# A change to a kernel

A Trainium2 kernel in Tile. Each change is traced through the code before it is run; then its result is given, and at the end why.

## The inputs

From the reference program:

~~~python
kernel_name = 'mk_pixart_seq_d1_seqx_r4_5fe24f'
~~~

The reference program's inputs, by name, type and shape:

~~~text
x: float32 [16, 256, 256]
cond_1024: float32 [16, 256]
ctx_1024: float32 [16, 256, 256]
L0_xcond_W_mod: float32 [256, 1536]
L0_xcond_b_mod: float32 [1536]
L0_xcond_W_qkv: float32 [256, 768]
L0_xcond_b_qkv: float32 [768]
L0_xcond_W_proj: float32 [256, 256]
L0_xcond_b_proj: float32 [256]
L0_xcond_W_qc: float32 [256, 256]
L0_xcond_b_qc: float32 [256]
L0_xcond_W_kvc: float32 [256, 512]
L0_xcond_b_kvc: float32 [512]
L0_xcond_W_cproj: float32 [256, 256]
L0_xcond_b_cproj: float32 [256]
L0_xcond_W_mlp1: float32 [256, 1024]
L0_xcond_b_mlp1: float32 [1024]
L0_xcond_W_mlp2: float32 [1024, 256]
L0_xcond_b_mlp2: float32 [256]
~~~

## The kernel

This version passes the check below.

~~~python
from collections import defaultdict
from contextlib import ExitStack
import concourse.bass as bass
import concourse.tile as tile
from concourse import mybir
from concourse.masks import make_identity
from concourse._compat import with_exitstack
F32 = mybir.dt.float32
F32R = mybir.dt.float32r
AF = mybir.ActivationFunctionType
ALU = mybir.AluOpType
AX = mybir.AxisListType
P = 128
EPS = 1e-6
@with_exitstack
def pixart_block(
    ctx: ExitStack,
    tc: tile.TileContext,
    x, cond, ctxt,
    W_mod, b_mod, W_qkv, W_proj, b_proj, W_qc, W_kvc,
    W_cproj, b_cproj, W_mlp1, W_mlp2, b_mlp2, bias_rows,
    out,
):
    nc = tc.nc
    B, N, H = x.shape
    NH = 16
    HD = H // NH
    SCALE = HD ** -0.5
    NT = N // P
    KC = H // P
    MLP = W_mlp1.shape[1]
    NF = MLP // P
    class InOrder:
        def __init__(self, eng, on):
            self.eng, self.on = eng, on
        def __getattr__(self, op):
            f = getattr(self.eng, op)
            def issue(*a, **k):
                i = f(*a, **k)
                return tc.keep_in_program_order(i) if self.on else i
            return issue
    E_ = {'L0': -16, 'L1': 1, 'S0': -7, 'A0': 0, 'T0': 1, 'H': (7, 11, 14, 15), 'S1': 5, 'A1': 7, 'L2': 9, 'T1': 9, 'S2': 32, 'AP': 23, 'DV': (0, 1), 'HP': (0, 0), 'BZ': {}, 'AV': {1: [(1, 3)], 5: [(0, 0)], 9: [(0, 1)], 13: [(0, 2)]}, 'W1P': [(-4, 4), (-4, 14), (-3, 7), (-3, 8), (-3, 12), (-3, 13), (-3, 15), (-2, 1), (-2, 11)], 'W2P': [(-2, 3), (-2, 5), (-2, 11), (-2, 13), (-1, 1), (-1, 3), (0, 0)], 'XP': 1, 'IL': 1, 'MF': 0, 'SH': 4, 'RAMP': 1, 'HA': 3, 'MP': 16, 'W': (7, 1, 0, 0), 'PRE': 'z0q first L0a L0b L0d z1kp z0k ld2 L1a first first T0t ld3 L1b z1qp first T0h T0l first one0 K0a z2kp z2qp rest K0b K0x0 L1d K0y0p L2a L2b first K0l K0l0 Q0a Q0b T1a Q0l Q0x0 Q0l0 Q0y0p Q0y1p T1b K0l1 Q0l1 K0y1p V0a K0x1p V0b K1a K1b K1p Q0x1 Q1a L2d s0.0 T2a s0.1 K1s Q1b T2p s0.4 s0.9 V1a s0.5 Q1p s0.3 V1b s0.6 K2a s0.7 s0.8 first s0.2 Q1s Q2a s0.12 m0.0 s0.13 one2 K2b s0.14 one1 Q2b s0.15 s0.11 rest s1.1', 'SL0': {0: 'Q2p s0.10', 1: 'V2a s1.0 K2p s1.4', 3: 's1.2 m0.1 s1.5', 5: 's1.7 s1.3', 7: 'rest', 8: 's1.6 s1.8 Q2s', 10: 'rest K2s s1.9 V2b', 11: 's1.10 s1.12', 12: 'm1.0 s1.11', 13: 's1.14', 15: 's1.15 s1.13'}, 'SL1': {0: 'rest', 3: 'rest', 8: 'rest', 12: 'rest'}}
    PE = InOrder(nc.tensor, True)
    ACT, DVE, POOL, SP = (InOrder(e, True) for e in (nc.scalar, nc.vector, nc.gpsimd, nc.sync))
    const = ctx.enter_context(tc.tile_pool(name="const", bufs=1))
    work = ctx.enter_context(tc.tile_pool(name="work", bufs=2))
    dram = ctx.enter_context(tc.tile_pool(name="dram", bufs=2, space=bass.MemoryType.DRAM))
    psum = ctx.enter_context(tc.tile_pool(name="psum", bufs=2, space=bass.MemoryType.PSUM))
    def ps_gen(name):
        return psum.tile([P, 512], F32, tag="gen", name=name, bufs=3)
    wz = const.tile([P, P], F32, name="wz")
    DVE.memset(wz, 0.0)
    ident = const.tile([P, P], F32, name="ident")
    make_identity(nc, ident)
    mhalf = const.tile([P, 2], F32, name="mhalf")
    POOL.memset(mhalf, -0.5)
    big = [const.tile([P, 2, 8, N], F32R, name=f"big{i}") for i in range(3)]
    vts = [const.tile([P, NT, NH, 32], F32, name=f"v{i}") for i in range(3)]
    wself = const.tile([P, 16, H], F32R, name="wself")
    ones = const.tile([8, N], F32, name="ones")
    DVE.memset(ones, 1.0)
    BMOD, BQKV, BQC, BKVC, BM1 = 0, 12, 18, 20, 24
    ct_ = work.tile([B, 2, H], F32, tag="qkh", name="c_sb", bufs=3)
    c_sb, th = ct_[:, 0], ct_[:, 1]
    SP.dma_start(c_sb, cond)
    X = {}
    def tok(ap, b):
        return ap[b].rearrange("(t p) h -> p t h", p=P)
    def load_x(b):
        X[b] = work.tile([P, NT, H], F32, tag="x", name=f"x_{b}", bufs=4)
        SP.dma_start(X[b], tok(x, b))
    load_x(0)
    brow = const.tile([32, P], F32, name="brow")
    SP.dma_start(brow, bias_rows)
    def stage(w_ap, c0, name, tag="pt", bufs=10):
        t = work.tile([P, KC, H], F32, tag=tag, name=name, bufs=bufs)
        SP.dma_start(t, w_ap[:, c0:c0 + H].rearrange("(k p) c -> p k c", p=P))
        return t
    def split(hi, lo, src, eng=POOL, hp=0):
        (DVE, POOL, ACT)[E_['HP'][hp]].tensor_copy(hi, src) if E_['HP'][hp] < 2 else ACT.copy(hi, src)
        eng.tensor_tensor(lo, src, hi, ALU.subtract)
    def wtile(name, c):
        return [const.tile([P, KC, c], F32R, name=f"{name}{s}") for s in ("h", "l")]
    Wq, Wk, Wv, Wp = [[wself[:, 4 * i:4 * i + 2], wself[:, 4 * i + 2:4 * i + 4]] for i in range(4)]
    Wqc = wtile("wqc", H)
    Wkc, Wvc, Wcp = wtile("wkc", H), wtile("wvc", H), wtile("wcp", H)
    cpT = const.tile([P, 12, B], F32, name="cpT")
    bqkv = const.tile([P, 6, B], F32, name="bqkv")
    sc1 = const.tile([P, 2, 2, B], F32, name="sc1")
    bT = const.tile([P, 32], F32, name="bT")
    sT = const.tile([P, KC, B], F32, name="sT")
    cb = const.tile([P, H], F32, name="cb")
    gd = dram.tile([B, 4, H], F32, name="gd", bufs=1)
    cd = dram.tile([1, H], F32, name="cd", bufs=1)
    def cols(dst, src, rhs, bias, name):
        pst = ps_gen(f"ps_{name}")
        n = 0
        for w in src:
            for t in range(w.shape[2] // P):
                for k in range(KC):
                    PE.matmul(pst[:, n * B:(n + 1) * B], w[:, k, t * P:(t + 1) * P], rhs[:, k],
                              start=(k == 0), stop=(k == KC - 1))
                n += 1
        DVE.tensor_tensor(dst, pst[:, :n * B].rearrange("p (n b) -> p n b", b=B),
                          bias.unsqueeze(2).to_broadcast([P, n, B]), ALU.add)
    def cols_wide(dst, w, lhs, bias, name):
        row = work.tile([B, H], F32, tag="xg", name=f"row_{name}")
        pst = ps_gen(f"ps_{name}")
        for k in range(KC):
            PE.matmul(pst[:B, :H], lhs[:, k], w[:, k], start=(k == 0), stop=(k == KC - 1))
        ACT.copy(row, pst[:B, :H])
        yield
        pst = ps_gen(f"psc_{name}")
        for n in range(KC):
            PE.transpose(pst[:, n * B:(n + 1) * B], row[:, n * P:(n + 1) * P], ident[:B, :B])
        DVE.tensor_tensor(dst, pst[:, :KC * B].rearrange("p (n b) -> p n b", b=B),
                          bias.unsqueeze(2).to_broadcast([P, KC, B]), ALU.add)
    def busy(n):
        if n == 0:
            return
        pst = psum.tile([P, 2, N], F32, tag="o", name="ps_warm", bufs=1)
        for _ in range(n):
            PE.matmul(pst[:, 0, :P], wz, wz, start=True, stop=True)
    def setup_first():
        wm = {c: stage(W_mod, c * H, f"wmod{c}") for c in (1, 0)}
        wk, wq = stage(W_qkv, H, "wk_f"), stage(W_qkv, 0, "wq_f")
        load_x(1)
        wv = stage(W_qkv, 2 * H, "wv_f")
        dummy = const.tile([P, 2], F32, name="dummy")
        ACT.activation(dummy, mhalf, AF.Tanh)
        ACT.activation(th, c_sb, AF.Tanh, scale=0.5)
        DVE.scalar_tensor_tensor(th, th, 1.0, c_sb, ALU.add, ALU.mult)
        DVE.tensor_scalar(th, th, 0.5, None, ALU.mult)
        for v in vts:
            POOL.memset(v[:, :, :, HD:], 1.0)
        yield
        busy(E_['W'][0])
        pst = ps_gen("ps_silu")
        for k in range(KC):
            PE.transpose(pst[:, k * B:(k + 1) * B], th[:, k * P:(k + 1) * P], ident[:B, :B])
        ACT.copy(sT.rearrange("p k b -> p (k b)"), pst[:, :KC * B])
        pst = ps_gen("ps_brow")
        PE.transpose(pst[:, :32], brow, ident[:32, :32])
        ACT.copy(bT, pst[:, :32])
        busy(E_['W'][1])
        ACT.copy(Wk[0], wk)
        POOL.tensor_tensor(Wk[1], wk, Wk[0], ALU.subtract)
        scale = cols_wide(cpT[:, 2:4], wm[1], sT, bT[:, BMOD + 2:BMOD + 4], "scale")
        shift = cols_wide(cpT[:, 0:2], wm[0], sT, bT[:, BMOD:BMOD + 2], "shift")
        next(scale)
        ACT.copy(Wq[0], wq)
        POOL.tensor_tensor(Wq[1], wq, Wq[0], ALU.subtract)
        next(shift)
        busy(E_['W'][2])
        yield
        next(scale, None)
        DVE.tensor_scalar(sc1[:, 0], cpT[:, 2:4], 1.0, None, ALU.add)
        yield
        next(shift, None)
        busy(E_['W'][3])
        yield
        cols(bqkv[:, 2:4], [wk], cpT, bT[:, BQKV + 2:BQKV + 4], "bk")
        yield
        cols(bqkv[:, 0:2], [wq], cpT, bT[:, BQKV:BQKV + 2], "bq")
        ACT.copy(Wv[0], wv)
        DVE.tensor_tensor(Wv[1], wv, Wv[0], ALU.subtract)
        yield
        cols(bqkv[:, 4:6], [wv], cpT, bT[:, BQKV + 4:BQKV + 6], "bv")
    def setup_rest():
        gA, bb = [work.tile([B, 2, H], F32, tag="pt", name=n, bufs=10) for n in ("gA", "bb")]
        bc = const.tile([1, H], F32, name="bc")
        wg, wp = stage(W_mod, 2 * H, "wga", "g", 4), stage(W_proj, 0, "wp_f", "g", 4)
        wkc, wqc = stage(W_kvc, 0, "wkc_f", "g", 4), stage(W_qc, 0, "wqc_f", "g", 4)
        wvc, wcp = stage(W_kvc, H, "wvc_f", "x1", 4), stage(W_cproj, 0, "wcp_f", "x1", 4)
        SP.dma_start(bb[:, 0], b_mod[2 * H:3 * H].partition_broadcast(B))
        SP.dma_start(bb[:, 1], b_proj.partition_broadcast(B))
        SP.dma_start(bc, b_cproj.partition_broadcast(1))
        yield
        pst = ps_gen("ps_ga")
        for k in range(KC):
            PE.matmul(pst[:B, :H], sT[:, k], wg[:, k], start=(k == 0), stop=(k == KC - 1))
        DVE.tensor_tensor(gA[:, 0], pst[:B, :H], bb[:, 0], ALU.add)
        yield
        pst = ps_gen("ps_pb")
        for k in range(KC):
            PE.matmul(pst[:B, :H], bqkv[:, 4 + k], wp[:, k], start=(k == 0), stop=(k == KC - 1))
        DVE.tensor_tensor(gA[:, 1], pst[:B, :H], bb[:, 1], ALU.add)
        DVE.tensor_tensor(gA[:, 1], gA[:, 1], gA[:, 0], ALU.mult)
        SP.dma_start(gd[:, 0:2], gA)
        yield
        split(Wp[0], Wp[1], wp)
        yield
        split(Wkc[0], Wkc[1], wkc)
        yield
        split(Wqc[0], Wqc[1], wqc)
        yield
        split(Wvc[0], Wvc[1], wvc)
        yield
        pst = ps_gen("ps_cb")
        for k in range(KC):
            PE.matmul(pst[:1, :H], bT[:, BKVC + 2 + k:BKVC + 3 + k], wcp[:, k],
                      start=(k == 0), stop=(k == KC - 1))
        DVE.tensor_tensor(bc, pst[:1, :H], bc, ALU.add)
        SP.dma_start(cd, bc)
        SP.dma_start(cb, cd[0].partition_broadcast(P))
        split(Wcp[0], Wcp[1], wcp)
    class Box:
        pass
    def layernorm(src, name):
        o = Box()
        def stats():
            o.st = work.tile([P, NT, 6], F32, tag="bnst", name=f"st_{name}")
            for t in range(NT):
                DVE.bn_stats(o.st[:, t], src()[:, t])
        def rstd():
            o.mv = work.tile([P, NT, 2], F32, tag="bnmv", name=f"mv_{name}")
            for t in range(NT):
                DVE.bn_aggr(o.mv[:, t], o.st[:, t])
            o.rs = work.tile([P, NT], F32, tag="rstd", name=f"rs_{name}")
            DVE.tensor_scalar(o.rs, o.mv[:, :, 1], EPS, None, ALU.add)
            POOL.tensor_tensor(o.rs, o.rs, mhalf, ALU.pow)
        def apply(eng="act"):
            o.xn = work.tile([P, NT, H], F32, tag="xn", name=f"xn_{name}")
            if eng == "act":
                nb = work.tile([P, NT], F32, tag="nb", name=f"nb_{name}")
                DVE.scalar_tensor_tensor(nb, o.mv[:, :, 0], -1.0, o.rs, ALU.mult, ALU.mult)
            for t in range(NT):
                if eng == "act":
                    ACT.activation(o.xn[:, t], src()[:, t], AF.Identity, bias=nb[:, t:t + 1],
                                   scale=o.rs[:, t:t + 1])
                else:
                    DVE.tensor_scalar(o.xn[:, t], src()[:, t], o.mv[:, t, 0:1], o.rs[:, t:t + 1],
                                      ALU.subtract, ALU.mult)
        o.steps = [stats, rstd, apply]
        return o
    def transposed(src, name, scale=None):
        o = Box()
        def turn():
            o.ps = ps_gen(f"psT_{name}")
            for f in range(KC):
                for t in range(NT):
                    PE.transpose(o.ps[:, f * N + t * P:f * N + (t + 1) * P],
                                 src()[:, t, f * P:(f + 1) * P], ident)
        def high():
            hi = work.tile([P, KC, N], F32R, tag="xTh", name=f"xTh_{name}")
            lo = work.tile([P, KC, N], F32R, tag="xTl", name=f"xTl_{name}")
            o.xT = (hi, lo)
            if scale is None:
                ACT.copy(hi.rearrange("p k n -> p (k n)"), o.ps)
            else:
                for f in range(KC):
                    ACT.activation(hi[:, f], o.ps[:, f * N:(f + 1) * N], AF.Identity, scale=scale[f])
        def low():
            hi, lo = o.xT
            if scale is None:
                DVE.tensor_tensor(lo.rearrange("p k n -> p (k n)"), o.ps,
                                  hi.rearrange("p k n -> p (k n)"), ALU.subtract)
            else:
                for f in range(KC):
                    DVE.scalar_tensor_tensor(lo[:, f], o.ps[:, f * N:(f + 1) * N], scale[f],
                                             hi[:, f], ALU.mult, ALU.subtract)
        def low_pool():
            hi, lo = o.xT
            y = work.tile([P, KC, N], F32, tag="A", name=f"y_{name}")
            for f in range(KC):
                ACT.activation(y[:, f], o.ps[:, f * N:(f + 1) * N], AF.Identity, scale=scale[f])
            POOL.tensor_tensor(lo, y, hi, ALU.subtract)
        o.parts = [turn, high, low]
        o.low_pool = low_pool
        o.steps = [lambda: (turn(), high()), low]
        return o
    def mm3(dst, W, f, xT):
        n = 0
        for k in range(KC):
            for a, b in ((W[0], xT[0]), (W[0], xT[1]), (W[1], xT[0])):
                PE.matmul(dst, a[:, k, f * P:(f + 1) * P], b[:, k],
                          start=(n == 0), stop=(n == 3 * KC - 1))
                n += 1
    def mm3_tok(dst, xT, t, W, kn=KC, start=True, stop=True):
        n = 0
        for k in range(kn):
            for a, b in ((xT[0], W[0]), (xT[0], W[1]), (xT[1], W[0])):
                PE.matmul(dst, a[:, k, t * P:(t + 1) * P], b[:, k],
                          start=(start and n == 0), stop=(stop and n == 3 * kn - 1))
                n += 1
    def to_stack(W, src, bias, dst, which, name):
        o = Box()
        lo_row = (2, 1)[which]
        def first():
            o.ps = ps_gen(f"ps_{name}")
            mm3(o.ps[:, 0:N], W, 0, src.xT)
        def second():
            mm3(o.ps[:, N:], W, 1, src.xT)
            o.hi = work.tile([P, KC, N], F32R, tag="qkh", name=f"h_{name}", bufs=3)
            for f in range(KC):
                ACT.activation(o.hi[:, f], o.ps[:, f * N:(f + 1) * N], AF.Identity, bias=bias[f])
        def low():
            o.lo = work.tile([P, KC, N], F32R, tag="qkl", name=f"l_{name}", bufs=3)
            for f in range(KC):
                DVE.scalar_tensor_tensor(o.lo[:, f], o.ps[:, f * N:(f + 1) * N], bias[f], o.hi[:, f],
                                         ALU.add, ALU.subtract)
        def low_pool():
            o.lo = work.tile([P, KC, N], F32R, tag="qkl", name=f"l_{name}", bufs=3)
            y = work.tile([P, KC, N], F32, tag="A", name=f"y_{name}")
            for f in range(KC):
                ACT.activation(y[:, f], o.ps[:, f * N:(f + 1) * N], AF.Identity, bias=bias[f])
            POOL.tensor_tensor(o.lo, y, o.hi, ALU.subtract)
        def send(f, part, q=SP):
            row = f * 64 + ((0, 3 - lo_row)[part] if part < 2 else lo_row)
            q.dma_start(dst[row:row + 4 * HD - 3:4].bitcast(F32), (o.hi if part < 2 else o.lo)[:, f].bitcast(F32))
        def send_all():
            for part in range(3):
                for f in range(KC):
                    send(f, part)
        o.send = send
        o.parts = [first, second, low]
        o.low_pool = low_pool
        o.steps = [first, second, lambda: (low(), send_all())]
        return o
    def to_v(W, src, vt, name):
        o = Box()
        def first():
            o.ps = ps_gen(f"psv_{name}")
            mm3_tok(o.ps[:, 0:H], src.xT, 0, W)
        def second():
            mm3_tok(o.ps[:, H:], src.xT, 1, W)
            ACT.copy(vt[:, :, :, 0:HD], o.ps.rearrange("p (t h i) -> p t h i", t=NT, h=NH))
        o.steps = [first, second]
        return o
    X1 = {}
    G = {}
    X2d = dram.tile([B, N, H], F32, name="x2d", bufs=1)
    def load(u):
        if u.kind == "s":
            load_x(u.b)
        else:
            u.ct = work.tile([P, NT, H], F32, tag="c", name=f"c_{u.b}")
            SP.dma_start(u.ct, tok(ctxt, u.b))
    def bc_t(ap):
        return ap.unsqueeze(1).to_broadcast([P, NT, H])
    def build_pre(u):
        b = u.b
        u.mx = None
        if u.kind == "s":
            ln = layernorm(lambda: X[b], f"s{b}")
            u.ln = [ln]
            T = transposed(lambda: ln.xn, f"s{b}", [sc1[:, 0, f, b:b + 1] for f in range(KC)])
            u.T = [T]
            u.K = to_stack(Wk, T, [bqkv[:, 2 + f, b:b + 1] for f in range(KC)], u.k, 1, f"k{b}")
            u.Q = to_stack(Wq, T, [bqkv[:, f, b:b + 1] for f in range(KC)], u.q, 0, f"q{b}")
            u.V = to_v(Wv, T, u.v, f"s{b}")
        else:
            lc = layernorm(lambda: u.ct, f"c{b}")
            lx = layernorm(lambda: X1[b], f"q{b}")
            def plus_cb():
                POOL.tensor_tensor(X1[b], X1[b], bc_t(cb), ALU.add)
            apply = lx.steps[2]
            lx.steps[2] = lambda: (apply(), plus_cb())
            u.ln = [lc, lx]
            Tc = transposed(lambda: lc.xn, f"c{b}")
            Tx = transposed(lambda: lx.xn, f"q{b}")
            u.T = [Tc, Tx]
            u.K = to_stack(Wkc, Tc, [bT[:, BKVC + f:BKVC + f + 1] for f in range(KC)], u.k, 1, f"kc{b}")
            u.Q = to_stack(Wqc, Tx, [bT[:, BQC + f:BQC + f + 1] for f in range(KC)], u.q, 0, f"qc{b}")
            u.V = to_v(Wvc, Tc, u.v, f"c{b}")
    def build_post(u):
        b, name = u.b, f"{u.kind}{u.b}"
        W = Wp if u.kind == "s" else Wcp
        o = Box()
        def begin():
            if u.kind == "c":
                return
            G[b] = work.tile([P, 2, H], F32, tag="g", name=f"g_{b}", bufs=4)
            SP.dma_start(G[b].rearrange("p a h -> p (a h)"),
                         gd[b, 0:2].rearrange("a h -> (a h)").partition_broadcast(P))
            o.xg = work.tile([P, NT, H], F32, tag="xg", name=f"xg_{b}")
            POOL.tensor_tensor(o.xg, X[b], bc_t(G[b][:, 1]), ALU.add)
        def turn(t):
            if t == 0:
                o.A = work.tile([P, NT, H], F32, tag="A", name=f"A_{name}")
            o.ps = ps_gen(f"psA{t}_{name}")
            for g in range(4):
                PE.transpose(o.ps[:, g * P:(g + 1) * P],
                             u.oT[g // 2][:, g % 2, t * P:(t + 1) * P], ident)
        def norm(t):
            pv = o.ps.rearrange("p (a r c) -> p a r c", a=8, r=2)
            rc = work.tile([P, 8, 2, 1], F32, tag="rc", name=f"rc{t}_{name}")
            DVE.reciprocal(rc, pv[:, :, :, HD:HD + 1])
            DVE.tensor_tensor(o.A[:, t].rearrange("p (r a i) -> p a r i", r=2, a=8),
                              pv[:, :, :, 0:HD], rc.to_broadcast([P, 8, 2, HD]), ALU.mult)
        aT = transposed(lambda: o.A, f"a{name}")
        def proj(t):
            if t == 0:
                o.pp = ps_gen(f"psP_{name}")
            mm3_tok(o.pp[:, t * H:(t + 1) * H], aT.xT, t, W)
        def end():
            pv = o.pp.rearrange("p (t h) -> p t h", t=NT)
            t1 = work.tile([P, NT, H], F32, tag="t1", name=f"t1_{name}")
            if u.kind == "s":
                DVE.tensor_tensor(t1, pv, bc_t(G[b][:, 0]), ALU.mult)
                X1[b] = work.tile([P, NT, H], F32, tag="x1", name=f"x1_{b}", bufs=4)
                POOL.tensor_tensor(X1[b], o.xg, t1, ALU.add)
            else:
                DVE.tensor_tensor(t1, pv, X1[b], ALU.add)
                SP.dma_start(tok(X2d, b), t1)
        u.post = [begin, lambda: turn(0), lambda: norm(0), lambda: turn(1), lambda: norm(1),
                  *aT.steps, lambda: proj(0), lambda: proj(1), end]
    def heads(g):
        return [(par, 2 * g + j) for j in range(2) for par in range(2)]
    def s_tile(u, g, par, t):
        pst = psum.tile([P, 512], F32, tag="s", name=f"s_{u.n}_{g}{par}{t}")
        for j in range(2):
            PE.matmul(pst[:, j * N:(j + 1) * N],
                      u.q[par * 64:par * 64 + 63, 2 * g + j, t * P:(t + 1) * P],
                      u.k[par * 64:par * 64 + 63, 2 * g + j, :], start=True, stop=True)
            if j == 0:
                yield
        if u.mx is None:
            u.mx = work.tile([P, 2, 2, 4, NT], F32, tag="mx", name=f"mx_{u.n}", bufs=3)
        outer = (g // 2, par) if u.halves else (par, g // 2)
        DVE.tensor_reduce(u.mx[:, outer[0], outer[1], 2 * (g % 2):2 * (g % 2) + 2, t],
                          pst.rearrange("p (j n) -> p j n", j=2), AX.X, ALU.max)
        yield
    def m_part(u, hf=None):
        mx = u.mx if hf is None else u.mx[:, hf]
        n, pairs = (32, slice(0, 8)) if hf is None else (16, slice(4 * hf, 4 * hf + 4))
        pst = ps_gen(f"psm_{u.n}_{hf}")
        PE.transpose(pst[:n, :P], mx.rearrange("p r f a t -> p (r f a t)" if hf is None else
                                               "p r a t -> p (r a t)"), ident)
        m = work.tile([n, P], F32R, tag="m", name=f"m_{u.n}_{hf}")
        ACT.mul(m, pst[:n, :P], -1.0)
        for par in range(2):
            SP.dma_start(u.q[par * 64 + 63:par * 64 + 64, pairs, :].bitcast(F32),
                         m[par * n // 2:(par + 1) * n // 2].bitcast(F32))
    def t_part(u, g, h):
        par, pair = heads(g)[h]
        pst = psum.tile([P, 512], F32, tag="st", name=f"st_{u.n}_{g}_{h}")
        for c in range(NT):
            PE.matmul(pst[:, c * N:(c + 1) * N],
                      u.k[par * 64:par * 64 + 64, pair, c * P:(c + 1) * P],
                      u.q[par * 64:par * 64 + 64, pair, :], start=True, stop=True)
            if c == 0:
                yield
        pt = work.tile([P, NT, N], F32, tag="pt", name=f"pt_{u.n}_{g}_{h}", bufs=10)
        ACT.activation(pt.rearrange("p c n -> p (c n)"), pst, AF.Exp, scale=SCALE)
        u.pt[g, h] = pt
        yield
    def in_turn(*pieces):
        for _ in range(2):
            for f in pieces:
                next(f)
    def av_part(u, g):
        if g % 2 == 0:
            u.po = psum.tile([P, 2, N], F32, tag="o", name=f"o_{u.n}_{g}", bufs=1)
        for c in range(NT):
            for h, (par, pair) in enumerate(heads(g)):
                PE.matmul(u.po[h * 32:(h + 1) * 32, g % 2], u.v[:, c, par * 8 + pair], u.pt[g, h][:, c],
                          start=(c == 0), stop=(c == NT - 1), tile_position=(0, h * 32))
        if g % 2 == 1:
            oT = work.tile([P, 2, N], F32, tag="oT", name=f"oT_{u.n}_{g}", bufs=4)
            last = u.n == nu - 1 and g == 3
            (DVE.tensor_copy if last else ACT.copy)(oT.rearrange("p g n -> p (g n)"),
                                                    u.po.rearrange("p g n -> p (g n)"))
            u.oT.append(oT)
    seq = [("s", b) for b in range(3)]
    for b in range(B):
        if b + 3 < B:
            seq.append(("s", b + 3))
        seq.append(("c", b))
    units = []
    for n, (kind, b) in enumerate(seq):
        u = Box()
        u.n, u.kind, u.b = n, kind, b
        u.qk, u.v = big[n % 3], vts[n % 3]
        u.q, u.k = u.qk[:, 0], u.qk[:, 1]
        u.oT, u.pt = [], {}
        u.ahead = 0 if n == len(seq) - 1 else min(E_['SH'], E_['RAMP'] * max(n - 1, 0))
        u.halves = u.ahead < E_['HA']
        units.append(u)
    nu = len(units)
    M = {}
    def mlp_load(b):
        m = M[b] = Box()
        m.h, m.hT = {}, {}
        m.xt = work.tile([P, NT, H], F32, tag="x", name=f"x2_{b}", bufs=4)
        SP.dma_start(m.xt, tok(X2d, b))
        m.ln = layernorm(lambda: m.xt, f"m{b}")
    def mlp_stats(b):
        M[b].ln.steps[0]()
        M[b].ln.steps[1]()
    def mlp_apply(b):
        M[b].ln.steps[2]("dve")
    def mlp_residual(b):
        m = M[b]
        m.g = work.tile([P, 2, H], F32, tag="g", name=f"gm_{b}", bufs=4)
        SP.dma_start(m.g.rearrange("p a h -> p (a h)"),
                     gd[b, 2:4].rearrange("a h -> (a h)").partition_broadcast(P))
        m.xg = work.tile([P, NT, H], F32, tag="xg", name=f"xmg_{b}")
        DVE.tensor_tensor(m.xg, m.xt, bc_t(m.g[:, 1]), ALU.add)
    def mlp_T(b):
        m = M[b]
        pst = ps_gen(f"psT_m{b}")
        for f in range(KC):
            for t in range(NT):
                PE.transpose(pst[:, f * N + t * P:f * N + (t + 1) * P],
                             m.ln.xn[:, t, f * P:(f + 1) * P], ident)
        y = work.tile([P, KC, N], F32, tag="A", name=f"xTf_m{b}")
        hi, lo = (Wkc, Wqc)[b % 2]
        for f in range(KC):
            DVE.tensor_scalar(y[:, f], pst[:, f * N:(f + 1) * N], sc1[:, 1, f, b:b + 1],
                              cpT[:, 6 + f, b:b + 1], ALU.mult, ALU.add)
        if b in E_['DV']:
            DVE.tensor_copy(hi, y)
        else:
            for f in range(KC):
                ACT.activation(hi[:, f], pst[:, f * N:(f + 1) * N], AF.Identity,
                               bias=cpT[:, 6 + f, b:b + 1], scale=sc1[:, 1, f, b:b + 1])
        DVE.tensor_tensor(lo, y, hi, ALU.subtract)
        m.xT = (hi, lo)
    NCH = NF // 2
    def mlp_first(b, c, park=None):
        tag = "st" if park is None else "s"
        ph = psum.tile([P, 2, N], F32, tag=tag, name=f"ph_{b}_{c}")
        for j in range(2):
            mm3(ph[:, j], W1, 2 * c + j, M[b].xT)
        if park is not None:
            kept = work.tile([P, 2, N], F32, tag=park[0], name=f"hk_{b}_{c}", bufs=park[1])
            for j in range(2):
                f = BM1 + 2 * c + j
                DVE.tensor_scalar(kept[:, j], ph[:, j], bT[:, f:f + 1], None, ALU.add)
            ph = kept
        M[b].h[c] = ph
    def mlp_gelu(b, c):
        ph = M[b].h.pop(c)
        hf = work.tile([P, 2, N], F32, tag="pt", name=f"hf_{b}_{c}", bufs=10)
        hh = work.tile([P, 2, N], F32R, tag="qkh", name=f"hh_{b}_{c}", bufs=3)
        hl = work.tile([P, 2, N], F32R, tag="qkl", name=f"hl_{b}_{c}", bufs=3)
        for dst in (hf, hh):
            if b == 0:
                ACT.activation(dst, ph, AF.Gelu_apprx_tanh)
                continue
            for j in range(2):
                f = BM1 + 2 * c + j
                ACT.activation(dst[:, j], ph[:, j], AF.Gelu_apprx_tanh, bias=bT[:, f:f + 1])
        POOL.tensor_tensor(hl, hf, hh, ALU.subtract)
        M[b].hT[c] = (hh, hl)
    def mlp_second(b, c):
        m = M[b]
        hT = m.hT.pop(c)
        if c == 0:
            m.po = [psum.tile([P, H], F32, tag=("s", "gen")[b % 2], name=f"po{t}_{b}", bufs=(2, 3)[b % 2])
                    for t in range(NT)]
        for t in range(NT):
            mm3_tok(m.po[t], hT, t, [W2[0][:, 2 * c:2 * c + 2], W2[1][:, 2 * c:2 * c + 2]],
                    kn=2, start=(c == 0), stop=(c == NCH - 1))
        if c == NCH - 1:
            t1 = work.tile([P, NT, H], F32, tag="t1", name=f"mt_{b}")
            for t in range(NT):
                DVE.tensor_tensor(t1[:, t], m.po[t], m.g[:, 0], ALU.mult)
            y = work.tile([P, NT, H], F32, tag="x1", name=f"y_{b}", bufs=4)
            DVE.tensor_tensor(y, m.xg, t1, ALU.add)
            SP.dma_start(tok(out, b), y)
    T_ = {'SELF': {'L': (0, 2, 4), 'T': (11, 12), 'K': (15, 18, 21), 'Q': (19, 20, 22), 'V': (23, 23)}, 'CROSS': {'L0': (1, 1, 6), 'L1': (2, 7, 12), 'T0': (11, 12), 'T1': (15, 17), 'K': (18, 18, 22), 'Q': (19, 20, 21), 'V': (22, 24)}, 'LAST': {'L0': (1, 1, 6), 'L1': (17, 17, 19), 'T0': (11, 12), 'T1': (21, 22), 'K': (15, 18, 19), 'Q': (24, 24, 25), 'V': (22, 27)}, 'POST': (3, 4, 4, 7, 7, 11, 12, 14, 14, 15), 'POSTC': (1, 3, 4, 7, 7, 11, 11, 13, 15, 15), 'FIRST': {'L0': (2, 3, 6), 'L1': (17, 18, 19), 'T0': (13, 14), 'T1': (21, 22), 'K': (17, 19, 20), 'Q': (23, 24, 25), 'V': (27, 28)}}
    W1P, W2P = E_['W1P'], E_['W2P']
    W1 = [wself[:, 8 * i:8 * i + 8].rearrange("p (k c) h -> p k (c h)", k=KC) for i in range(2)]
    W2 = [big[2][:, 0], big[2][:, 1]]
    def mlp_w1():
        wf = [stage(W_mlp1, j * H, f"w1_{j}", "x", 4) for j in range(4)]
        wm = [stage(W_mod, c * H, f"wmod{c}", "g", 4) for c in (3, 4)]
        for j, t in enumerate(wf):
            yield
            c = slice(j * H, (j + 1) * H)
            split(W1[0][:, :, c], W1[1][:, :, c], t, hp=1)
        yield
        for k in (0, 2):
            yield from cols_wide(cpT[:, 6 + k:8 + k], wm[k // 2], sT, bT[:, BMOD + 6 + k:BMOD + 8 + k], f"cpm{k}")
        DVE.tensor_scalar(sc1[:, 1], cpT[:, 8:10], 1.0, None, ALU.add)
    def mlp_w2():
        wf = []
        for j in range(4):
            wf.append(work.tile([P, 2, H], F32, tag="x", name=f"w2_{j}", bufs=4))
            SP.dma_start(wf[j], W_mlp2[j * H:(j + 1) * H].rearrange("(k p) c -> p k c", p=P))
        wgm = stage(W_mod, 5 * H, "wgm", "g", 4)
        gB, bb = [work.tile([B, 2, H], F32, tag="c", name=n) for n in ("gB", "bb2")]
        SP.dma_start(bb[:, 0], b_mod[5 * H:6 * H].partition_broadcast(B))
        SP.dma_start(bb[:, 1], b_mlp2.partition_broadcast(B))
        for j, t in enumerate(wf):
            yield
            split(W2[0][:, 2 * j:2 * j + 2], W2[1][:, 2 * j:2 * j + 2], t, hp=1)
        yield
        pst = ps_gen("ps_gm")
        for k in range(KC):
            PE.matmul(pst[:B, :H], sT[:, k], wgm[:, k], start=(k == 0), stop=(k == KC - 1))
        DVE.tensor_tensor(gB[:, 0], pst[:B, :H], bb[:, 0], ALU.add)
        DVE.tensor_tensor(gB[:, 1], bb[:, 1], gB[:, 0], ALU.mult)
        SP.dma_start(gd[:, 2:4], gB)
    for u in units:
        build_pre(u)
        build_post(u)
    at = defaultdict(list)
    def place(n, steps, periods):
        for f, p in zip(steps, periods, strict=True):
            at[n + p // 16, p % 16].append(f)
    tiles, maxima = defaultdict(list), defaultdict(list)
    for u in units[1:]:
        def score(d, g, *a):
            d[g // 16, g % 16].append((u, *a))
        g = 16 * (u.n - 1) - u.ahead
        if u.halves:
            score(maxima, g + 17, 1)
        if u.n == 1:
            continue
        for i in range(16):
            par = (i + u.ahead) % 2 if E_['XP'] else i // 2 % 2
            score(tiles, g + i, i // 4, par, i // 2 % 2 if E_['XP'] else i % 2)
        if u.halves:
            score(maxima, g + 9, 0)
        else:
            score(maxima, g + E_['MP'])
    for n, u in enumerate(units):
        if n > 2:
            t = T_["SELF" if u.kind == "s" else "FIRST" if u.b == 0 else "LAST" if u.b == B - 1 else "CROSS"]
            if u.kind == "s":
                place(n - 3, u.ln[0].steps, t["L"])
                place(n - 3, u.T[0].steps, t["T"])
            else:
                for i in range(2):
                    place(n - 3, u.ln[i].steps, t[f"L{i}"])
                    place(n - 3, u.T[i].steps, t[f"T{i}"])
            for k in "KQV":
                place(n - 3, getattr(u, k).steps, t[k])
        place(n + 1, u.post, T_["POST" if u.kind == "s" else "POSTC"])
    w1, w2, first, rest = mlp_w1(), mlp_w2(), setup_first(), setup_rest()
    def run(*steps):
        for f in steps:
            f()
    u0, u1 = units[:2]
    def one_rows(i):
        for par in range(2):
            SP.dma_start(big[i][par * 64 + 63:par * 64 + 64, 1].bitcast(F32), ones)
    u2 = units[2]
    word = {}
    for n, v in (("0", u0), ("1", u1), ("2", u2)):
        for c in "KQV":
            o = getattr(v, c)
            for k, f in zip("abc", o.steps):
                word[c + n + k] = f
        for k, f in zip("abc", v.ln[0].steps):
            word["L" + n + k] = f
        word["L" + n + "d"] = lambda v=v: v.ln[0].steps[2]("dve")
        for k, f in zip("ab", v.T[0].steps):
            word["T" + n + k] = f
    for n, v in (("0", u0), ("1", u1), ("2", u2)):
        word["T" + n + "t"], word["T" + n + "h"], word["T" + n + "l"] = v.T[0].parts
        word["T" + n + "p"] = v.T[0].low_pool
        for c in "KQ":
            o = getattr(v, c)
            word[c + n + "l"] = o.parts[2]
            word[c + n + "p"] = o.low_pool
            for f in range(KC):
                for q, k in enumerate("xyl"):
                    word[f"{c}{n}{k}{f}"] = lambda o=o, q=q, f=f: o.send(f, q)
                    word[f"{c}{n}{k}{f}p"] = lambda o=o, q=q, f=f: o.send(f, q, POOL)
            word[c + n + "s"] = lambda o=o: [o.send(f, q) for f in range(KC) for q in range(3)]
    for n in range(2):
        for i in range(16):
            word[f"s{n}.{i}"] = lambda n=n, i=i: in_turn(s_tile(units[n], i // 4, i // 2 % 2, i % 2))
        for h in range(2):
            word[f"m{n}.{h}"] = lambda n=n, h=h: m_part(units[n], h)
    for n in range(3):
        word[f"one{n}"] = lambda n=n: one_rows(n)
    for n in range(3):
        for h, c in enumerate("qk"):
            for e, q in (("", DVE), ("p", POOL)):
                word[f"z{n}{c}{e}"] = lambda n=n, h=h, q=q: q.memset(big[n][:, h].bitcast(F32), 0.0)
    for n in range(9):
        word[f"b{n}"] = lambda n=n: busy(n)
    word["ld2"], word["ld3"] = lambda: load(units[2]), lambda: load(units[3])
    word["rest"] = lambda: next(rest, None)
    word["first"] = lambda: next(first, None)
    for w in E_['PRE'].split():
        word[w]()
    for p, ws in E_['SL0'].items():
        at[0, p] = [word[w] for w in ws.split()] + at[0, p]
    for p, ws in E_['SL1'].items():
        at[1, p] = [word[w] for w in ws.split()] + at[1, p]
    ACT.on = POOL.on = SP.on = False
    at_end = defaultdict(list)
    def end(p, f, *a):
        at_end[p // 16 - 1, p % 16].append(lambda: f(*a))
    for b in range(2):
        end(E_[f"L{b}"], mlp_load, b)
        end(E_[f"S{b}"], mlp_stats, b)
        end(E_[f"A{b}"], mlp_apply, b)
        end(E_[f"T{b}"], mlp_T, b)
    for c, p in enumerate(E_['H']):
        end(p, mlp_first, 0, c, (("c", 2), ("x1", 4))[c // 2])
    end(E_['L2'], mlp_load, 2)
    for n, u in enumerate(units):
        nxt = units[n + 1] if n + 1 < nu else None
        ACT.on = n >= nu - 1
        for p in range(16):
            if E_['MF']:
                for a in maxima[n, p]:
                    m_part(*a)
            pieces = [t_part(u, p // 4, p % 4 ^ E_['XP'])] + [s_tile(*a) for a in tiles[n, p]]
            if E_['IL']:
                in_turn(*pieces[:2])
            else:
                for q in pieces[:2]: in_turn(q)
            for q in pieces[2:]: in_turn(q)
            if not E_['MF']:
                for a in maxima[n, p]:
                    m_part(*a)
            for back, g in E_['AV'].get(p, ()):
                if n >= back:
                    av_part(units[n - back], g)
            for f in at[n, p]:
                f()
            if (n - nu, p) in W1P:
                next(w1, None)
            if (n - nu, p) in W2P:
                next(w2, None)
            for f in at_end[n - nu, p]:
                f()
            if p == 5 and n + 4 < nu:
                load(units[n + 4])
    for p in range(16):
        for back, g in E_['AV'].get(p, ()):
            if back:
                av_part(units[-1], g)
    pst = iter(units[-1].post)
    chunks = [(b, c) for b in range(B) for c in range(NCH)]
    mlp_first(*chunks[4])
    mlp_gelu(*chunks[0])
    next(pst)()
    mlp_first(*chunks[5])
    next(pst)()
    next(pst)()
    for i, (b, c) in enumerate(chunks):
        ACT.on = i < E_['AP']
        if i + 1 < len(chunks):
            mlp_gelu(*chunks[i + 1])
        if c == 0 and 0 < b < B - 1:
            mlp_T(b + 1)
        if i > 3 and i + 2 < len(chunks):
            mlp_first(*chunks[i + 2])
        if i > 0:
            mlp_second(*chunks[i - 1])
        for _, f in zip(range(2), pst):
            f()
        if c == 1 and b + 2 < B:
            mlp_stats(b + 2)
            mlp_apply(b + 2)
        if c == 2:
            mlp_residual(b)
        if c == 3 and b + 3 < B:
            mlp_load(b + 3)
    mlp_second(*chunks[-1])
_P = 'L0_xcond_'
_INS = ['x', 'cond_1024', 'ctx_1024'] + [_P + n for n in (
    'W_mod', 'b_mod', 'W_qkv', 'W_proj', 'b_proj', 'W_qc', 'W_kvc',
    'W_cproj', 'b_cproj', 'W_mlp1', 'W_mlp2', 'b_mlp2')] + ['bias_rows']
_OUTS = [((16, 256, 256), 'float32')]
def _layout(inputs):
    import numpy as _np
    def heads_inner(a):
        s = a.shape
        return a.reshape(s[:-1] + (s[-1] // 128, 8, 16)).swapaxes(-1, -2).reshape(s)
    a = {n: _np.asarray(v) for n, v in inputs.items()}
    for n, c in (("qkv", 512), ("qc", 256), ("kvc", 256)):
        for k in ("W_", "b_"):
            k = _P + k + n
            a[k] = _np.concatenate([heads_inner(a[k][..., :c]), a[k][..., c:]], axis=-1)
    a["bias_rows"] = _np.concatenate(
        [a[_P + n].reshape(-1, 128) for n in ("b_mod", "b_qkv", "b_qc", "b_kvc", "b_mlp1")])
    return {n: _np.ascontiguousarray(v) for n, v in ((n, a[n]) for n in _INS)}
def kernel(**inputs):
    import numpy as _np
    import concourse.bacc as _bacc
    import concourse.tile as _tile
    from concourse import mybir as _mybir
    from concourse.bass_utils import run_bass_kernel_spmd as _run
    nc = _bacc.Bacc("TRN2", target_bir_lowering=False, num_devices=1)
    arrays, args = {}, []
    for name, a in _layout(inputs).items():
        arrays[f"in_{name}_dram"] = a
        args.append(nc.dram_tensor(f"in_{name}_dram", a.shape, _mybir.dt.from_np(a.dtype), kind="ExternalInput").ap())
    for i, (shape, dtype) in enumerate(_OUTS):
        dt = _mybir.dt.from_np(_np.dtype(dtype))
        args.append(nc.dram_tensor(f"out_{i}_dram", shape, dt, kind="ExternalOutput").ap())
    with _tile.TileContext(nc, schedule_with_timeline_sim=True) as tc:
        pixart_block(tc, *args)
    r = _run(nc, [arrays], core_ids=[0])
    return r.results[0]["out_0_dram"]
~~~

## The check

Each version is built for the chip and then run in the instruction-level simulator with its race detector on. The run must end, and the outputs must be finite and agree with the reference within bounds. A version can fail by a data race, a semaphore race, a deadlock, NaN or inf, wrong values, a read of memory that it has not written, or a refusal by the build. The simulator fills memory that was never written with NaN and refuses most reads of bytes that still belong to an earlier tile. Tile gives a tile its slot at its first write; tiles of one tag take their slots in the order in which the code first writes them, while other ready work may be reordered; a deadlock over slots is found when the kernel is built. The race detector takes semaphore waits and drains, with what follows from them, as order. Queue order serves between TensorE's matmuls and transposes, except in the row-tile case below; on another engine it does not order a compute instruction's write after an earlier compute instruction's read, whatever the distance. It also counts as data races, when nothing orders them, two engines on one PSUM bank and 32-partition quadrant, reads included; two matmuls from different row tiles of one tiling mode into one bank and quadrant; and two Pool instructions in which different Q7 cores both read or both write the same 16 partitions, the cores being counted from each operand's start partition. A wait on an engine's compute instruction covers its earlier compute instructions. Most reads of SBUF or PSUM bytes last written under another tensor's name are refused, padding included.

## Change 1, to the kernel above

~~~diff
--- before.py
+++ after.py
@@ -39,7 +39,7 @@
                 i = f(*a, **k)
                 return tc.keep_in_program_order(i) if self.on else i
             return issue
-    E_ = {'L0': -16, 'L1': 1, 'S0': -7, 'A0': 0, 'T0': 1, 'H': (7, 11, 14, 15), 'S1': 5, 'A1': 7, 'L2': 9, 'T1': 9, 'S2': 32, 'AP': 23, 'DV': (0, 1), 'HP': (0, 0), 'BZ': {}, 'AV': {1: [(1, 3)], 5: [(0, 0)], 9: [(0, 1)], 13: [(0, 2)]}, 'W1P': [(-4, 4), (-4, 14), (-3, 7), (-3, 8), (-3, 12), (-3, 13), (-3, 15), (-2, 1), (-2, 11)], 'W2P': [(-2, 3), (-2, 5), (-2, 11), (-2, 13), (-1, 1), (-1, 3), (0, 0)], 'XP': 1, 'IL': 1, 'MF': 0, 'SH': 4, 'RAMP': 1, 'HA': 3, 'MP': 16, 'W': (7, 1, 0, 0), 'PRE': 'z0q first L0a L0b L0d z1kp z0k ld2 L1a first first T0t ld3 L1b z1qp first T0h T0l first one0 K0a z2kp z2qp rest K0b K0x0 L1d K0y0p L2a L2b first K0l K0l0 Q0a Q0b T1a Q0l Q0x0 Q0l0 Q0y0p Q0y1p T1b K0l1 Q0l1 K0y1p V0a K0x1p V0b K1a K1b K1p Q0x1 Q1a L2d s0.0 T2a s0.1 K1s Q1b T2p s0.4 s0.9 V1a s0.5 Q1p s0.3 V1b s0.6 K2a s0.7 s0.8 first s0.2 Q1s Q2a s0.12 m0.0 s0.13 one2 K2b s0.14 one1 Q2b s0.15 s0.11 rest s1.1', 'SL0': {0: 'Q2p s0.10', 1: 'V2a s1.0 K2p s1.4', 3: 's1.2 m0.1 s1.5', 5: 's1.7 s1.3', 7: 'rest', 8: 's1.6 s1.8 Q2s', 10: 'rest K2s s1.9 V2b', 11: 's1.10 s1.12', 12: 'm1.0 s1.11', 13: 's1.14', 15: 's1.15 s1.13'}, 'SL1': {0: 'rest', 3: 'rest', 8: 'rest', 12: 'rest'}}
+    E_ = {'L0': -16, 'L1': 1, 'S0': -7, 'A0': 0, 'T0': 1, 'H': (7, 11, 14, 15), 'S1': 5, 'A1': 7, 'L2': 9, 'T1': 9, 'S2': 32, 'AP': 23, 'DV': (0, 1), 'HP': (0, 0), 'BZ': {}, 'AV': {1: [(1, 2), (1, 3)], 9: [(0, 0), (0, 1)]}, 'AHEAD': (0, 0, 0, 0, 0, 2), 'W1P': [(-4, 4), (-4, 14), (-3, 7), (-3, 8), (-3, 12), (-3, 13), (-3, 15), (-2, 1), (-2, 11)], 'W2P': [(-2, 3), (-2, 5), (-2, 11), (-2, 13), (-1, 1), (-1, 3), (0, 0)], 'XP': 1, 'IL': 1, 'MF': 0, 'SH': 4, 'RAMP': 1, 'HA': 3, 'MP': 16, 'W': (7, 1, 0, 0), 'PRE': 'z0q first L0a L0b L0d z1kp z0k ld2 L1a first first T0t ld3 L1b z1qp first T0h T0l first one0 K0a z2kp z2qp rest K0b K0x0 L1d K0y0p L2a L2b first K0l K0l0 Q0a Q0b T1a Q0l Q0x0 Q0l0 Q0y0p Q0y1p T1b K0l1 Q0l1 K0y1p V0a K0x1p V0b K1a K1b K1p Q0x1 Q1a L2d s0.0 T2a s0.1 K1s Q1b T2p s0.4 s0.9 V1a s0.5 Q1p s0.3 V1b s0.6 K2a s0.7 s0.8 first s0.2 Q1s Q2a s0.12 m0.0 s0.13 one2 K2b s0.14 one1 Q2b s0.15 s0.11 rest s1.1', 'SL0': {0: 'Q2p s0.10', 1: 'V2a s1.0 K2p s1.4', 3: 's1.2 m0.1 s1.5', 5: 's1.7 s1.3', 7: 'rest', 8: 's1.6 s1.8 Q2s', 10: 'rest K2s s1.9 V2b', 11: 's1.10 s1.12', 12: 'm1.0 s1.11', 13: 's1.14', 15: 's1.15 s1.13'}, 'SL1': {0: 'rest', 3: 'rest', 8: 'rest', 12: 'rest'}}
     PE = InOrder(nc.tensor, True)
     ACT, DVE, POOL, SP = (InOrder(e, True) for e in (nc.scalar, nc.vector, nc.gpsimd, nc.sync))
     const = ctx.enter_context(tc.tile_pool(name="const", bufs=1))
@@ -72,7 +72,7 @@
     load_x(0)
     brow = const.tile([32, P], F32, name="brow")
     SP.dma_start(brow, bias_rows)
-    def stage(w_ap, c0, name, tag="pt", bufs=10):
+    def stage(w_ap, c0, name, tag="pt", bufs=14):
         t = work.tile([P, KC, H], F32, tag=tag, name=name, bufs=bufs)
         SP.dma_start(t, w_ap[:, c0:c0 + H].rearrange("(k p) c -> p k c", p=P))
         return t
@@ -167,7 +167,7 @@
         yield
         cols(bqkv[:, 4:6], [wv], cpT, bT[:, BQKV + 4:BQKV + 6], "bv")
     def setup_rest():
-        gA, bb = [work.tile([B, 2, H], F32, tag="pt", name=n, bufs=10) for n in ("gA", "bb")]
+        gA, bb = [work.tile([B, 2, H], F32, tag="pt", name=n, bufs=14) for n in ("gA", "bb")]
         bc = const.tile([1, H], F32, name="bc")
         wg, wp = stage(W_mod, 2 * H, "wga", "g", 4), stage(W_proj, 0, "wp_f", "g", 4)
         wkc, wqc = stage(W_kvc, 0, "wkc_f", "g", 4), stage(W_qc, 0, "wqc_f", "g", 4)
@@ -377,13 +377,13 @@
             POOL.tensor_tensor(o.xg, X[b], bc_t(G[b][:, 1]), ALU.add)
         def turn(t):
             if t == 0:
-                o.A = work.tile([P, NT, H], F32, tag="A", name=f"A_{name}")
-            o.ps = ps_gen(f"psA{t}_{name}")
+                o.A, o.ps = work.tile([P, NT, H], F32, tag="A", name=f"A_{name}"), {}
+            o.ps[t] = ps_gen(f"psA{t}_{name}")
             for g in range(4):
-                PE.transpose(o.ps[:, g * P:(g + 1) * P],
+                PE.transpose(o.ps[t][:, g * P:(g + 1) * P],
                              u.oT[g // 2][:, g % 2, t * P:(t + 1) * P], ident)
         def norm(t):
-            pv = o.ps.rearrange("p (a r c) -> p a r c", a=8, r=2)
+            pv = o.ps[t].rearrange("p (a r c) -> p a r c", a=8, r=2)
             rc = work.tile([P, 8, 2, 1], F32, tag="rc", name=f"rc{t}_{name}")
             DVE.reciprocal(rc, pv[:, :, :, HD:HD + 1])
             DVE.tensor_tensor(o.A[:, t].rearrange("p (r a i) -> p a r i", r=2, a=8),
@@ -441,7 +441,7 @@
                       u.q[par * 64:par * 64 + 64, pair, :], start=True, stop=True)
             if c == 0:
                 yield
-        pt = work.tile([P, NT, N], F32, tag="pt", name=f"pt_{u.n}_{g}_{h}", bufs=10)
+        pt = work.tile([P, NT, N], F32, tag="pt", name=f"pt_{u.n}_{g}_{h}", bufs=14)
         ACT.activation(pt.rearrange("p c n -> p (c n)"), pst, AF.Exp, scale=SCALE)
         u.pt[g, h] = pt
         yield
@@ -474,7 +474,7 @@
         u.qk, u.v = big[n % 3], vts[n % 3]
         u.q, u.k = u.qk[:, 0], u.qk[:, 1]
         u.oT, u.pt = [], {}
-        u.ahead = 0 if n == len(seq) - 1 else min(E_['SH'], E_['RAMP'] * max(n - 1, 0))
+        u.ahead = 0 if n == len(seq) - 1 else (*E_['AHEAD'], *[E_['SH']] * n)[n]
         u.halves = u.ahead < E_['HA']
         units.append(u)
     nu = len(units)
@@ -532,7 +532,7 @@
         M[b].h[c] = ph
     def mlp_gelu(b, c):
         ph = M[b].h.pop(c)
-        hf = work.tile([P, 2, N], F32, tag="pt", name=f"hf_{b}_{c}", bufs=10)
+        hf = work.tile([P, 2, N], F32, tag="pt", name=f"hf_{b}_{c}", bufs=14)
         hh = work.tile([P, 2, N], F32R, tag="qkh", name=f"hh_{b}_{c}", bufs=3)
         hl = work.tile([P, 2, N], F32R, tag="qkl", name=f"hl_{b}_{c}", bufs=3)
         for dst in (hf, hh):
@@ -560,7 +560,14 @@
             y = work.tile([P, NT, H], F32, tag="x1", name=f"y_{b}", bufs=4)
             DVE.tensor_tensor(y, m.xg, t1, ALU.add)
             SP.dma_start(tok(out, b), y)
-    T_ = {'SELF': {'L': (0, 2, 4), 'T': (11, 12), 'K': (15, 18, 21), 'Q': (19, 20, 22), 'V': (23, 23)}, 'CROSS': {'L0': (1, 1, 6), 'L1': (2, 7, 12), 'T0': (11, 12), 'T1': (15, 17), 'K': (18, 18, 22), 'Q': (19, 20, 21), 'V': (22, 24)}, 'LAST': {'L0': (1, 1, 6), 'L1': (17, 17, 19), 'T0': (11, 12), 'T1': (21, 22), 'K': (15, 18, 19), 'Q': (24, 24, 25), 'V': (22, 27)}, 'POST': (3, 4, 4, 7, 7, 11, 12, 14, 14, 15), 'POSTC': (1, 3, 4, 7, 7, 11, 11, 13, 15, 15), 'FIRST': {'L0': (2, 3, 6), 'L1': (17, 18, 19), 'T0': (13, 14), 'T1': (21, 22), 'K': (17, 19, 20), 'Q': (23, 24, 25), 'V': (27, 28)}}
+    T_ = {
+        "SELF": {"L": (0, 2, 6), "T": (10, 12), "K": (18, 18, 20), "Q": (20, 20, 22), "V": (22, 26)},
+        "CROSS": {"L0": (0, 2, 6), "L1": (4, 6, 8), "T0": (10, 12), "T1": (12, 14),
+                  "K": (18, 18, 20), "Q": (20, 20, 22), "V": (22, 26)},
+        "FIRST": {"L0": (0, 2, 6), "L1": (18, 18, 20), "T0": (10, 12), "T1": (22, 24),
+                  "K": (18, 18, 20), "Q": (24, 24, 26), "V": (28, 28)},
+        "POST": (0, 6, 8, 6, 8, 10, 12, 14, 14, 16),
+    }
     W1P, W2P = E_['W1P'], E_['W2P']
     W1 = [wself[:, 8 * i:8 * i + 8].rearrange("p (k c) h -> p k (c h)", k=KC) for i in range(2)]
     W2 = [big[2][:, 0], big[2][:, 1]]
@@ -619,7 +626,7 @@
             score(maxima, g + E_['MP'])
     for n, u in enumerate(units):
         if n > 2:
-            t = T_["SELF" if u.kind == "s" else "FIRST" if u.b == 0 else "LAST" if u.b == B - 1 else "CROSS"]
+            t = T_["SELF" if u.kind == "s" else "FIRST" if u.b in (0, B - 1) else "CROSS"]
             if u.kind == "s":
                 place(n - 3, u.ln[0].steps, t["L"])
                 place(n - 3, u.T[0].steps, t["T"])
@@ -629,7 +636,7 @@
                     place(n - 3, u.T[i].steps, t[f"T{i}"])
             for k in "KQV":
                 place(n - 3, getattr(u, k).steps, t[k])
-        place(n + 1, u.post, T_["POST" if u.kind == "s" else "POSTC"])
+        place(n + 1, u.post, T_["POST"] if n + 2 < nu else (*T_["POST"][:-1], 15))
     w1, w2, first, rest = mlp_w1(), mlp_w2(), setup_first(), setup_rest()
     def run(*steps):
         for f in steps:
@@ -699,31 +706,28 @@
     for n, u in enumerate(units):
         nxt = units[n + 1] if n + 1 < nu else None
         ACT.on = n >= nu - 1
-        for p in range(16):
-            if E_['MF']:
-                for a in maxima[n, p]:
+        for p in range(0, 16, 2):
+            even, odd = [[s_tile(*a) for a in tiles[n, q]] for q in (p, p + 1)]
+            in_turn(t_part(u, p // 4, p % 4 ^ 1), *even[:1])
+            in_turn(*odd[:1], t_part(u, p // 4, p % 4))
+            for f in even[1:] + odd[1:]:
+                in_turn(f)
+            for q in (p, p + 1):
+                for back, g in E_['AV'].get(q, ()):
+                    if n >= back:
+                        av_part(units[n - back], g)
+            for q in (p, p + 1):
+                for a in maxima[n, q]:
                     m_part(*a)
-            pieces = [t_part(u, p // 4, p % 4 ^ E_['XP'])] + [s_tile(*a) for a in tiles[n, p]]
-            if E_['IL']:
-                in_turn(*pieces[:2])
-            else:
-                for q in pieces[:2]: in_turn(q)
-            for q in pieces[2:]: in_turn(q)
-            if not E_['MF']:
-                for a in maxima[n, p]:
-                    m_part(*a)
-            for back, g in E_['AV'].get(p, ()):
-                if n >= back:
-                    av_part(units[n - back], g)
-            for f in at[n, p]:
-                f()
-            if (n - nu, p) in W1P:
-                next(w1, None)
-            if (n - nu, p) in W2P:
-                next(w2, None)
-            for f in at_end[n - nu, p]:
-                f()
-            if p == 5 and n + 4 < nu:
+                for f in at[n, q]:
+                    f()
+                if (n - nu, q) in W1P:
+                    next(w1, None)
+                if (n - nu, q) in W2P:
+                    next(w2, None)
+                for f in at_end[n - nu, q]:
+                    f()
+            if p == 4 and n + 4 < nu:
                 load(units[n + 4])
     for p in range(16):
         for back, g in E_['AV'].get(p, ()):
~~~

### Trace

1. The hunks, in order.
   - `E_`: `'AV'` becomes `{1: [(1, 2), (1, 3)], 9: [(0, 0), (0, 1)]}` (PSUM tag "o", tags "pt" and "oT"), and `'AHEAD': (0, 0, 0, 0, 0, 2)` is added.
   - `stage`, `gA`/`bb`, `t_part`, `mlp_gelu`: tag "pt" goes from 10 to 14 slots.
   - `turn`/`norm`: `o.ps` becomes a dict, so psA0 and psA1 (tag "gen", 3 banks) may both be live.
   - `u.ahead` is taken from `AHEAD`. It moves the score tiles (tag "s") and the `m_part` calls (tag "gen").
   - `T_`: new periods for layernorm, transposes, K, Q, V and post. `LAST` and `POSTC` are gone, and `u.b in (0, B - 1)` uses `FIRST`.
   - `place` of the post: `end` at 16, or 15 for the last two units.
   - Main loop: periods are taken two at a time, with scores, AV, then maxima and placed steps per period.

2. Space for "pt". Each tile is 2·256·4 = 2048 B, so growth is 8192 B.
   - const: big 49152, vts 12288, wself 16384, the eight Wqc/Wkc/Wvc/Wcp tiles 16384, wz and ident 1024, ones 1024, brow 512, cb 1024, bc 1024. The cpT, bqkv, sc1, bT and sT tiles take 1664, and mhalf and dummy 64 padded. Sum 100544.
   - work: x 8192, pt 28672, qkh and qkl 12288, xg 4096, g 8192, x1 8192, c, xn, A, xTh, xTl and t1 24576, oT 8192, small tags about 1856. Sum 104256.
   - Total 204800 B. The Trainium skill's SBUF page gives about 208 KiB (212992 B) usable, so it fits with 8 KiB left. PSUM is gen 3 + o 1 + s 2 + st 2 = 8 banks, unchanged.

3. Could "pt" run out under the new AV? At pair p=0 of slot n, eight tiles of unit n-1 (g 2, 3) are live and two new ones are written, making 10. The AVs at period 1 then free eight. At pair p=8, g 0 and 1 hold eight and two of g 2 are new, again 10. Fourteen slots suffice.

4. Does every AV have its operands? `(0, 0)` and `(0, 1)` run after pair p=8, and g 1 was produced in p=4..7. `(1, 2)` and `(1, 3)` follow the complete previous unit. The tail loop calls `av_part(units[-1], 2)` and then 3. `u.po` is claimed at even g and copied at odd g each time. `turn(0)` at period 6 reads oT[1], copied at period 1. This closes.

5. Does `(*E_['AHEAD'], *[E_['SH']] * n)[n]` index correctly? n=0..4 give 0, n=5 gives 2, n=6 takes the first 4, and the last unit gives 0. Thus `u.halves` is true for n ≤ 5 and the last. Tile indices use `(i + u.ahead) % 2`, and with even values all 16 (g, par, t) are visited once. No fault here.

6. Now the gen banks in a steady slot s. `at` holds the post of s-2, then the post of s-1, then pre of s+2 (periods 16 and up), then pre of s+3.
   - Period 0: `end` of s-2 frees pp.
   - Period 2: K first and second of s+2 claim psK.
   - Period 4: K low frees psK, then Q first and second claim psQ.
   - Period 6: turn(0) and turn(1) of s-1 claim psA0 and psA1, so three banks are live. Q low frees psQ, and V first claims that bank.
   - Period 8: norm(0) and norm(1) free psA0 and psA1.
   - Period 10: V second, with its ACT copy, frees psV after the post's transpose claims one.
   
   So from the end of period 6 until period 8 all three gen banks are held by psA0, psA1 and psV.

7. Does any other `ps_gen` fall at period 6 (after its steps) or at period 7? `m_part` calls it: `pst = ps_gen(f"psm_{u.n}_{hf}")`.
   - n = 2, 3, 4 (ahead 0): g = 16(n-1), half 0 at g+9, which is period 9, after the norms. Half 1 at g+17, period 1. Both clear.
   - n ≥ 6 (ahead 4): g+16 gives period 12. The norms are past. Clear.
   - n = 5 (ahead 2): g = 64-2 = 62. Half 1 at 79 = (4, 15). Half 0 at 71 = (4, 7). This is the window.

8. Slot 4 in full.
   - Units are s0, s1, s2, s3, c0, s4, c1, so unit 5 is s4 and unit 6 is c1.
   - The post of unit 3 is at `place(4, ...)`: both turns at (4, 6), both norms at (4, 8).
   - Unit 6 uses CROSS, V (22, 26), placed from slot 3: V first at (4, 6), V second at (4, 10).
   - At q=6: psA0 and psA1 are written by `PE.transpose`, Q low frees psQ, and V first writes psV.
   - At q=7: `for a in maxima[n, q]: m_part(*a)` issues `PE.transpose(pst[:n, :P], ...)` into a fourth gen tile.

   It needs one of three banks. psA0 and psA1 are released by the DVE reads in norm(0) and norm(1), and psV by the copy after V second's matmuls. All of these are written later.

9. Can the norms overtake and release a bank? DVE and PE are built with `InOrder(..., True)` and never switched off; only `ACT.on = POOL.on = SP.on = False`.
   - Pair p=8 first issues `s_tile` for tiles (4, 8) and (4, 9), which are unit 5's i = 10 and 11 (62+10 = 72, 73). Each ends in `DVE.tensor_reduce`.
   - Only afterwards does q=8 issue norm(0).
   - The reduce waits for its s matmuls on PE, which come after the `m_part` transpose in PE program order. That transpose waits for norm(0), norm(1) or V second. Norm(0) stands behind the reduce on DVE, and V second stands behind the transpose on PE.

   The ring is closed: m_part transpose → norm(0) → tensor_reduce → s matmul → m_part transpose. No free bank or reordering breaks it.

10. Did the old lines allow the ring? There `turn(0)` at 4 and `norm(0)` at 4 came together, likewise turn(1) and norm(1) at 7, so psA0 and psA1 were never both held across a period. The dict and the (6, 6, 8, 8) periods create the double hold.

11. Remaining places. `o.A` is written by norm after the turns and shares tag "A" with two slots; `aT` consumes it at period 10. The early setup words are unchanged, with tiles of units 0 and 1 still from `word`. The post of a unit with `end` at 16 holds pp into the next slot's period 0. There is one pp, and no gen claim stands before that `end` except at most one `m_part`. No second ring is needed for the forecast.

12. Weighing. Space, AV order and indexing hold. The gen ring at slot 4, period 7 holds on every schedule, since it rests only on three banks and the kept program order of PE and DVE. A slot deadlock is found while the kernel is built, before any run, so the forecast is a deadlock.

Verdict before the run: it deadlocks (chance of passing: 4 in 100).

### Result

The version deadlocked.

~~~text
DeadlockException: Deadlock detected!
Tile c_4_3333 (needed by I-3334, InstDMACopy from kernel.py::39) is waiting for a slot of tag 'c' of pool 'work' (bufs=2); all of that tag's slots are held by c_2_1977, c_3_2662.
Tile g_7_4585 (needed by I-4586, InstDMACopy from kernel.py::39) is waiting for a slot of tag 'g' of pool 'work' (bufs=4); all of that tag's slots are held by g_3_1881, g_4_2572, g_5_3243, g_6_3914.
Tile xg_5_3245 (needed by I-3246, InstTensorTensor from kernel.py::39) is waiting for a slot of tag 'xg' of pool 'work' (bufs=2); all of that tag's slots are held by xg_3_1883, xg_4_2574.
Tile psm_5_0_2029 (needed by I-2030, InstMatmult from kernel.py::39) is waiting for a slot of tag 'gen' of pool 'psum' (bufs=3); all of that tag's slots are held by psA0_s3_1998, psA1_s3_2003, psv_c1_2017.
Tile x_9_4330 (needed by I-4331, InstDMACopy from kernel.py::39) is waiting for a slot of tag 'x' of pool 'work' (bufs=4); all of that tag's slots are held by x_5_1617, x_6_2317, x_7_2988, x_8_3659.
If the tiles on a line above must be live at the same time, raise bufs= for their tag or give some of them another tag.
  line 796, in kernel: with _tile.TileContext(nc, schedule_with_timeline_sim=True) as tc:
~~~

## Trying a fix

Steps 7 to 9 found this fault: the `gen` line has psm_5_0_2029 waiting while psA0_s3_1998, psA1_s3_2003 and psv_c1_2017 hold all three banks. The call must come after both norms of slot 4; delaying half 0 by `u.ahead` moves unit 5 alone.

~~~diff
--- before.py
+++ after.py
@@ -622,5 +622,5 @@
             score(tiles, g + i, i // 4, par, i // 2 % 2 if E_['XP'] else i % 2)
         if u.halves:
-            score(maxima, g + 9, 0)
+            score(maxima, g + 9 + u.ahead, 0)
         else:
             score(maxima, g + E_['MP'])
~~~

Half 0 of unit 5 moves from 71 to 73, period (4, 9), where both norms are already issued and only psV stays held. Its scores end at 69 and its first use is at 80. The other halved units have ahead 0 and stay put. The fourth gen claim is gone; the remaining risk is a later slot wait hidden by this one, such as the three `xTh` tiles around periods 10 to 14, which the projections should release. Chance of passing: 80 in 100.

The patched version passed the check.

The pass confirms that moving half 0 of unit 5 to period 9 removes the deadlock, and that the 14 `pt` slots fit; the patched version was not run on a chip. It cures the fault for the check and gives up two periods of lead for that `m_part`. "The call must come after both norms of slot 4" is too strong: at period 8, behind tiles 10 and 11, only norm(0) need free a bank.

## Why change 1 failed

The rule that decides the case comes from the code and the message: a first write waits for a slot while PE and DVE keep program order, so the step that frees the slot may not stand behind work that needs the waiting write. Before the change unit 5 had ahead 4: one `m_part` at period 12. The single `o.ps` with adjoining turns and norms also kept one post bank at a time.

On a chip. The build stops while the instructions are being ordered, so no program exists and nothing reaches a chip.

The trace in hindsight. The forecast was right, by the real cause. Steps 6 to 9 decided it.

Step 11 is false: "no gen claim stands before that `end` except at most one `m_part`". W1P's (-3, 15) is the seventh `next(w1)`; it claims ps_gen twice in `cols_wide` (psc_cpm0, ps_cpm2) between proj at 14 and `end` at 16.

Step 7's "n ≥ 6 (ahead 4)" misses the last unit, whose ahead is 0, with maxima at periods 9 and 1.

Step 10's "`turn(0)` at 4 and `norm(0)` at 4" holds for POST only; POSTC has 3 and 4.

None of these touches the ring. The failing build stopped before any run; the patched version ran with the space of step 2 and the AV order of step 4 unchanged, and passed.

To carry over. When a schedule change lets two PSUM tiles of one tag stay live across periods, list every claim of that tag in the window, `m_part` at its shifted period included. Then check whether each step that would release a slot stands, in kept program order, behind work that needs the waiting write; here `norm(0)` stood on DVE behind a reduce of matmuls that follow the waiting transpose on PE.
